# A change to a kernel

A Trainium2 kernel in raw Bass. Each change is traced through the code before it is run; then its result is given, and at the end why.

## The inputs

From the reference program:

~~~python
kernel_name = 'mk_conv_attn_hybrid_d2_conv_nchw768_r4_b6fe8a'
~~~

The reference program's inputs, by name, type and shape:

~~~text
x: float32 [4, 192, 16, 16]
L0_conv_w1: float32 [2, 8, 24, 24]
L0_conv_b1: float32 [2, 8, 24]
L0_conv_w2: float32 [2, 8, 24, 24]
L0_conv_b2: float32 [2, 8, 24]
L1_attn_w_qkv: float32 [192, 576]
L1_attn_b_qkv: float32 [576]
L1_attn_w_proj: float32 [192, 192]
L1_attn_b_proj: float32 [192]
L1_ffn_w_gate: float32 [192, 16]
L1_ffn_expert_bias: float32 [16]
L1_ffn_wg: float32 [16, 192, 384]
L1_ffn_wu: float32 [16, 192, 384]
L1_ffn_wd: float32 [16, 384, 192]
L1_ffn_swg: float32 [192, 384]
L1_ffn_swu: float32 [192, 384]
L1_ffn_swd: float32 [384, 192]
~~~

## The kernel

This version passes the check below. Parts that the changes do not touch are left out, as marked.

~~~python
from contextlib import ExitStack
import numpy as np
import concourse.bass as bass
from concourse import mybir
F32 = mybir.dt.float32
BF16 = mybir.dt.bfloat16
F16 = mybir.dt.float16
F32R = mybir.dt.float32r
I32 = mybir.dt.int32
U32 = mybir.dt.uint32
ALU = mybir.AluOpType
ACT = mybir.ActivationFunctionType
AX = mybir.AxisListType
B, C, H, W = 4, 192, 16, 16
N = H * W
TOK = B * N
NT = TOK // 128
CH = C // 2
WF = W // 2 + 1
MODES = H * WF
MA = 80
# ... lines 22 to 27 left out
HEADS, HD = 12, 16
QUAD = 4
QUADS = HEADS // QUAD
UNITS = 2 * QUADS
LEAD = 3
SPAN = B * UNITS
SCALE = HD ** -0.5
# ... lines 35 to 42 left out
assert 2 * TILES >= HALVES_MAX and 2 * TILES <= 64
assert SURE % 2 == 0 and TILES % 2 == 1
# ... lines 45 to 51 stand in the diff
assert BEFORE * GU <= E * GU - SPECTRAL
# ... lines 53 to 60 stand in the diff
    h, w = np.meshgrid(np.arange(H), np.arange(W), indexing="ij")
    k1, k2 = np.meshgrid(np.arange(H), np.arange(WF), indexing="ij")
    turn = (np.outer(h.ravel(), k1.ravel()) % H) / H + (np.outer(w.ravel(), k2.ravel()) % W) / W
    angle = 2 * np.pi * turn
    forward = np.concatenate([np.cos(angle), -np.sin(angle)], 1) / np.sqrt(N)
    twice = np.where((k2.ravel() == 0) | (k2.ravel() == W // 2), 1.0, 2.0)[:, None]
    real, imag = twice * np.cos(angle).T / np.sqrt(N), -twice * np.sin(angle).T / np.sqrt(N)
    order = np.arange(N).reshape(N // 4, 4).T.ravel()
    inverse = np.zeros((128, 3, N))
# ... lines 70 to 72 left out
    f = np.concatenate([
        forward.reshape(2, 128, 2 * MODES).transpose(1, 0, 2).reshape(128, -1),
        inverse.reshape(128, -1),
        np.eye(128),
        np.tile(np.arange(128), (128, 1)),
# ... lines 78 to 83 stand in the diff
    g = np.concatenate([before, np.ones((128, 128)), upto[:, :E]], 1)
    return f, g.astype(mybir.dt.np(BF16))
F_FWD = 0
F_INV = F_FWD + 2 * 2 * MODES
F_IDENT = F_INV + 3 * N
F_IOTA = F_IDENT + 128
# ... lines 90 to 96 stand in the diff
        def sb(name, shape, dt=F32):
            return ctx.enter_context(nc.sbuf_tensor(name, shape, dt))
# ... lines 99 to 102 left out
        cf = sb("cf", [128, F_ALL - F_IDENT])
        cb = sb("cb", [128, 256 + E], BF16)
        table = lambda start, end: cf[:, start - F_IDENT:end - F_IDENT]
        ident = table(F_IDENT, F_IOTA)
# ... lines 107 to 125 stand in the diff
        clipped = carve(2 * 2 * C).rearrange("p (s c) -> p s c", s=2)
        y_low = carve(B * 2 * C).rearrange("p (b q r c) -> p b q r c", b=B, q=GROUPS, r=2)
        y_high = carve(B * C).rearrange("p (b c) -> p b c", b=B)
        w2 = carve(GROUPS * 2 * GC).rearrange("p (q r o) -> p q r o", q=GROUPS, r=2)
        assert at[0] <= (E - LATE) * GU
# ... lines 131 to 136 left out
        assert at[0] == E * GU
        wgate = sb("wgate", [128, 2, E])
        carve(0, E * GU + 4 * (GU + DN) + 4 * TILE - 40 * N)
        assert at[0] >= (E - LATE) * GU
        qk_sb = carve(2 * QUADS * 2 * N).rearrange("p (s m n) -> p s m n", s=2 * QUADS, m=2)
        q_shifted = carve(QUADS * N).rearrange("p (s n) -> p s n", s=QUADS)
        negmax = carve(QUADS * 2 * 128).rearrange("p (s q f) -> p s q f", s=QUADS, q=2)
        v_sb = carve(2 * 2 * HEADS * 32).rearrange("p (s k h d) -> p s k h d", s=2, k=2, h=HEADS)
# ... lines 145 to 158 stand in the diff
        std = carve(NT)
# ... lines 160 to 170 stand in the diff
        xhat2 = carve(NT * C).rearrange("p (t c) -> p t c", t=NT)
        assert at[0] <= after_xT
        carve(0, after_xT)
        hid_s = carve(FC * 512).rearrange("p (f n) -> p f n", f=FC)
        silu_s = [carve(512) for _ in range(2)]
# ... lines 176 to 181 left out
        temporary = at[0]
# ... lines 183 to 206 left out
        xg = carve(2 * C, x_base + B * 2 * N).rearrange("p (s c) -> p s c", s=2)
# ... lines 208 to 210 left out
        assert at[0] <= after_xT
# ... lines 212 to 215 left out
        assert at[0] <= x_base
        y_back = carve(NT * TOPK * C, 0).rearrange("p (t k c) -> p t k c", t=NT, k=TOPK)
        out_T = carve(B * 2 * N).rearrange("p (b k n) -> p b k n", b=B, k=2)
# ... lines 219 to 221 left out
        bank = [grid[:, i, :] for i in range(QUAD)] + [ctx.enter_context(nc.psum_tensor(f"bank{i}", [128, 512], F32)) for i in range(QUAD, 8)]
        names = """ld_fwd ld_const ld_w1 ld_w2 ld_res ld_attn ld_qkv ld_shared ld_experts ld_late
# ... lines 224 to 230 stand in the diff
        padded_ready ended_ready is_part_ready is_tile_ready id_tile_ready expert_ready used_ready loop_act loop_dve pair_ready slot_pair_ready scattered slot_token_ready
        sg_done su_done silu_s_ready hid_s_ready shared_done shared_ready
        xg_done xgT_ready w_gu_ready w_gu_first w_dn_ready gate_up_done silu_ready hidden_ready hT_done hT_ready down_done y_out_ready
        mixed half_mixed outT_done outT_ready stored""".split()
        S = {n: sem(n) for n in names}
# ... lines 236 to 256 left out
        def max_banks(n):
            i = 0 if n == 0 else 2
            return slice(i, i + 2)
# ... lines 260 to 267 stand in the diff
                    yield bank[(3 * pair + b % 2) % 4][0:MA, 0:2 * C], y_low[0:MA, b].rearrange("p q r c -> p (q r c)")
# ... lines 269 to 272 left out
        def load_blocks(queue, dst, src, sem):
            for k in range(2):
                i, o = slice(BLK * k, BLK * k + BLK), slice(BLK * k, BLK * k + BLK)
                im = slice(IM + BLK * k, IM + BLK * k + BLK)
                block_k = src.rearrange("r (q k) i o -> k r i q o", k=2)[k]
                for r in range(2):
                    queue.dma_start(dst[i, :, r, o], block_k[r]).then_inc(sem, 16)
                    queue.dma_start(dst[im, :, 1 - r, o], block_k[r]).then_inc(sem, 16)
        @block.sync
        def _(sp):
            sp.dma_start(fwd, a["tables_f32"][:, F_FWD:F_INV].rearrange("p (k m) -> p k m", k=2)).then_inc(S["ld_fwd"], 16)
            for b in (1, 3):
                load_pixels(sp, b)
            sp.wait_ge(S["zeroed"], 3)
            load_blocks(sp, w2, a["w2"], S["ld_w2"])
            sp.dma_start(w2[GC:GC + 1, :, :, :], a["b2"].rearrange("r n o -> r (n o)").rearrange("r (q c) -> q r c", c=GC).unsqueeze(0)).then_inc(S["ld_w2"], 16)
            sp.dma_start(inv, a["tables_f32"][:, F_INV:F_IDENT].rearrange("p (k n) -> p k n", k=3)).then_inc(S["ld_const"], 16)
            sp.dma_start(cf[:, :], a["tables_f32"][:, F_IDENT:]).then_inc(S["ld_const"], 16)
# ... lines 291 to 301 stand in the diff
            sp.dma_start(bproj[:, :], a["b_proj"].partition_broadcast(128)).then_inc(S["ld_attn"], 16)
            sp.dma_start(wgate[0:CH, :, :], a["w_gate"].rearrange("(k p) n -> p k n", k=2)).then_inc(S["ld_attn"], 16)
            sp.dma_start(wgate[CH:CH + 1, 1, :], a["expert_bias"].unsqueeze(0)).then_inc(S["ld_attn"], 16)
            sg = shared_gu[0:CH, :].rearrange("p (k f) -> p k f", k=2)
            sp.dma_start(sg[:, :, 0:FF], a["swg"].rearrange("(k p) f -> p k f", k=2)).then_inc(S["ld_shared"], 16)
            sp.dma_start(sg[:, :, FF:], a["swu"].rearrange("(k p) f -> p k f", k=2)).then_inc(S["ld_shared"], 16)
            sp.dma_start(shared_dn[:, :].rearrange("p (k c) -> p k c", k=FC),
                         a["swd"].rearrange("(k p) c -> p k c", k=FC)).then_inc(S["ld_shared"], 16)
            def load_expert(e, sem):
                sp.dma_start(gu_e(e)[:, 0:FF], a["wg"][e][0:128, :]).then_inc(sem, 16)
                sp.dma_start(gu_e(e)[:, FF:2 * FF], a["wu"][e][C - 128:C, :]).then_inc(sem, 16)
                sp.dma_start(gu_e(e)[64:128, 2 * FF:], a["wg"][e][128:C, :]).then_inc(sem, 16)
                sp.dma_start(gu_e(e)[0:64, 2 * FF:], a["wu"][e][0:C - 128, :]).then_inc(sem, 16)
            for e in range(BEFORE):
                load_expert(e, S["ld_experts"])
            for e in range(E):
                sp.dma_start(dn_e(e).rearrange("p (k c) -> p k c", k=FC), a["wd"][e].rearrange("(k p) c -> p k c", k=FC)).then_inc(S["ld_experts"], 16)
            sp.wait_ge(S["tok_ready"], B)
            for e in range(BEFORE, E - LATE):
                load_expert(e, S["ld_late"])
            sp.wait_ge(S["st_done"], UNITS * B)
            for e in range(E - LATE, E):
                load_expert(e, S["ld_late"])
            sp.wait_ge(S["scattered"], 1)
            for t in range(NT):
                sp.dma_start(y_back[:, t].rearrange("p k c -> p (k c)"),
                             pair_rows[TOPK * TILE * t:TOPK * TILE * (t + 1), :].rearrange("(p k) c -> p (k c)", k=TOPK)).then_inc(back[t], 16)
            for b in range(B):
                sp.wait_ge(S["outT_ready"], b + 1)
                sp.dma_start(out[b].rearrange("(k p) h w -> p k (h w)", k=2), out_T[0:CH, b]).then_inc(S["stored"], 16)
            sp.wait_ge(S["stored"], 16 * B)
        @block.gpsimd
        def _(pool):
# ... lines 335 to 337 left out
            nc.gpsimd.memset(pix[:, :, 2 * C:], 0.0).then_inc(S["zeroed"], 1)
# ... lines 339 to 358 stand in the diff
            pool.wait_ge(S["is_tile_ready"], 1)
            nc.gpsimd.tensor_tensor(id_tile, is_tile, pair_id.unsqueeze(2).broadcast_to([128, NT * TOPK, 32]), ALU.mult).then_inc(S["id_tile_ready"], 1)
# ... lines 361 to 402 left out
        def _(act):
# ... lines 404 to 407 left out
            with nc.allow_non_contiguous_dma(reason="a bias per channel"):
                for r in range(2):
                    act.dma_start(b1[IM * r:IM * r + GC, :], a["b1"][r].rearrange("n o -> (n o)").rearrange("(q p) -> p q", p=GC)).then_inc(S["ld_w1"], 16)
            for b in range(B):
                act.wait_ge(S["spec_done"], 2 * b + 1)
                act.activation(spec[:, 0:2, b * MODES:(b + 1) * MODES],
                               bank[2 * b][:, 0:2 * MODES].rearrange("p (q m) -> p q m", q=2), ACT.Copy).then_inc(S["spec_act"], 1)
            act.wait_ge(S["ld_w1"], 10 * 16)
            for v in range(2 * GROUPS):
                bp, q = v // GROUPS, v % GROUPS
                act.wait_ge(S["hid_done"], v + 1)
                act.activation(hid[:, q, bp * 2 * MODES:(bp + 1) * 2 * MODES],
                               bank[4 + v % 4][:, 0:2 * MODES], ACT.Relu, bias=b1[:, q:q + 1]).then_inc(S["hid_ready"], 1)
            act.wait_ge(S["eps_set"], 1)
            act.activation(warm, eps_col, ACT.Sqrt)
            def token_major(s):
                pair, h = s // 2, s % 2
                act.wait_ge(S["tok_done"], s + 1)
                dst = tok[:, 4 * pair + h:4 * pair + h + 3:2, :].rearrange("p b (g i) -> p b g i", i=3)
                src = bank[s][:, 0:3 * 128].rearrange("p (i b g) -> p b g i", i=3, b=2)
                act.activation(dst, src, ACT.Copy).then_inc(S["tok_ready"], 1)
            def deviations(tiles, mv, std_sem):
                act.wait_ge(S[mv], tiles.stop)
# ... lines 431 to 442 stand in the diff
                act.wait_ge(S["v_done"], b + 1)
                if b >= 2:
                    act.wait_ge(S["pv_done"], QUADS * (b - 1))
                act.activation(v_sb[:, b % 2, :, :, 0:HD],
                               bank[7][:, 0:2 * C].rearrange("p (k h d) -> p k h d", k=2, d=HD), ACT.Copy).then_inc(S["v_ready"], 1)
            def tokens_for_experts(b):
                act.wait_ge(S["x2T_done"], b + 1)
                act.activation(x2T[0:CH, b, :, :], x2T_bank(b)[0:CH, :].rearrange("p (k n) -> p k n", k=2), ACT.Copy).then_inc(S["x2T_ready"], 1)
# ... lines 451 to 460 left out
            for s in range(2, 4):
# ... lines 462 to 467 stand in the diff
                xT_rows(b)
            queries_keys(2)
            values(0)
            for n in range(SPAN):
# ... lines 472 to 476 left out
                if n % 2 and (n + 5) // 2 < B * QUADS:
# ... lines 478 to 490 left out
            def columns(t, p):
# ... lines 492 to 494 left out
                act.activation(xgT[:, p], bank[5][:, 0:256].rearrange("p (k n) -> p k n", k=2), ACT.Copy).then_inc(S["xgT_ready"], 1)
            def expert(t, h):
                return act.value_load(expert_i[0:1, bass.ds(2 * t + h, 1)], min_val=0, max_val=E - 1)
            def down_weights(t, p):
                if not (isinstance(t, int) and t < 2):
                    act.wait_ge(S["down_done"], t - 1)
                for h in range(2):
                    act.activation(w_dn[:, p, h, :], dn_e(expert(t, h)), ACT.Copy).then_inc(S["w_dn_ready"], 1)
# ... lines 503 to 507 left out
            def hidden_columns(t):
# ... lines 509 to 511 left out
                act.activation(hiddenT, bank[4][:, 0:FF], ACT.Copy).then_inc(S["hT_ready"], 1)
# ... lines 513 to 525 left out
            act.activation(w_gu[:, 0, 1, :], gu_e(expert(0, 1)), ACT.Copy).then_inc(S["w_gu_first"], 1)
# ... lines 527 to 536 left out
            act.activation(ended_act, eps_col, ACT.Copy).then_inc(S["loop_act"], 1)
            for u in range(FC + 1, 2 * FC):
                shared_silu(u)
            for b in range(B):
                act.wait_ge(S["outT_done"], b + 1)
                act.activation(out_T[0:CH, b, :, :], bank[b][0:CH, :].rearrange("p (k n) -> p k n", k=2), ACT.Copy).then_inc(S["outT_ready"], 1)
        @block.vector
        def _(dve):
            vec = nc.vector
            vec.memset(eps_col, EPS).then_inc(S["eps_set"], 1)
            for b in range(B):
                dve.wait_ge(S["spec_done"], 2 * b + 2)
                vec.tensor_copy(spec[:, 2:4, b * MODES:(b + 1) * MODES],
                                bank[2 * b + 1][:, 0:2 * MODES].rearrange("p (q m) -> p q m", q=2)).then_inc(S["spec_dve"], 1)
                if b == 1:
# ... lines 552 to 569 stand in the diff
                dve.wait_ge(S["img_done"], z + 1)
                vec.tensor_tensor(img[:, pair, 384 * jj:384 * jj + 384], bank[4 + z][:, 0:384],
                                  x_res[:, pair, 384 * jj:384 * jj + 384], ALU.add).then_inc(S["img_ready"], 1)
# ... lines 573 to 579 left out
            def normal(tiles, dst, part, sem_std, sem_rstd, sem_out):
                dve.wait_ge(S[sem_std], part + 1)
                vec.reciprocal(rstd[:, tiles.start:tiles.stop], std[:, tiles.start:tiles.stop]).then_inc(S[sem_rstd], 1)
                dve.wait_ge(S[sem_rstd], part + 1)
# ... lines 584 to 589 stand in the diff
                    dve.wait_ge(S["bias_zeroed"], BIAS_SET)
                dve.wait_ge(S["smax_done"], n + 1)
                if pair == 0 and g >= QUADS:
                    dve.wait_ge(S["rT_done"], g - QUADS + 1)
                col = 64 * pair + HD
                vec.tensor_reduce(negmax[:, g % QUADS, :, col:col + 33:32].rearrange("p q h -> p h q"),
                                  grid[:, max_banks(n), :].rearrange("p h (q n) -> p h q n", q=2), AX.X, ALU.max, negate=True).then_inc(S["smax_ready"], 1)
            def shift_queries(g):
                dve.wait_ge(S["rT_done"], g + 1)
                if g >= QUADS:
                    dve.wait_ge(S["st_done"], 2 * (g - QUADS) + 2)
                vec.tensor_tensor(q_shifted[:, g % QUADS], bank[5][:, 0:N], qk_sb[:, g % (2 * QUADS), 0], ALU.add).then_inc(S["shift_ready"], 1)
            def normalise(quad):
                b, j = quad // QUADS, quad % QUADS
                pv = bank[6][:, 0:N]
# ... lines 605 to 607 left out
                vec.reciprocal(recip, by_query[:, HD::32]).then_inc(S["recip_ready"], 1)
                dve.wait_ge(S["recip_ready"], quad + 1)
                vec.transpose(den, recip.unsqueeze(2).broadcast_to([128, N // 32, 32])).then_inc(S["den_ready"], 1)
# ... lines 611 to 613 left out
                vec.tensor_tensor(o_sb[:, b % 2, j], pv, den, ALU.mult).then_inc(S["norm_ready"], 1)
            def add_attention(b):
                dve.wait_ge(S["proj_done"], b + 1)
                if b == 0:
                    dve.wait_ge(S["tok_b_ready"], 1)
                vec.tensor_tensor(tok[:, 2 * b:2 * b + 2, :], tok_b[:, 2 * b:2 * b + 2, :],
                                  bank[7][:, 0:2 * C].rearrange("p (h c) -> p h c", h=2), ALU.add).then_inc(S["attn_ready"], 1)
            for z in range(3):
                add_input(z)
            for half in range(2):
                statistics(HALVES[half], "stats_ready", "mv_ready", lambda t: dve.wait_ge(S["tok_ready"], 2 * (t // 4) + t % 2 + 1))
# ... lines 625 to 632 stand in the diff
                b, u = n // UNITS, n % UNITS
                if n % 2 and n + 1 < SPAN:
# ... lines 635 to 648 left out
            def shared_hidden(u):
# ... lines 650 to 653 left out
                vec.tensor_tensor(hid_s[:, u % FC, :], silu_s[u % 2], bank[shared_banks(u)[1]][:, :], ALU.mult).then_inc(S["hid_s_ready"], 1)
            def shared_rows(u):
                dve.wait_ge(S["shared_done"], u + 1)
                vec.tensor_tensor(tok_b[:, 2 * u:2 * u + 2, :], tok[:, 2 * u:2 * u + 2, :],
                                  bank[7 - u % 2][:, 0:2 * C].rearrange("p (h c) -> p h c", h=2), ALU.add).then_inc(S["shared_ready"], 1)
# ... lines 659 to 707 left out
            vec.tensor_tensor(is_tile, iota[:, 0:32].unsqueeze(1).broadcast_to([128, pairs, 32]),
                              tile_f.unsqueeze(2).broadcast_to([128, pairs, 32]), ALU.is_equal).then_inc(S["is_tile_ready"], 1)
            vec.tensor_tensor(is_part, iota.unsqueeze(1).broadcast_to([128, pairs, 128]),
                              part_f.unsqueeze(2).broadcast_to([128, pairs, 128]), ALU.is_equal).then_inc(S["is_part_ready"], 1)
# ... lines 712 to 714 left out
            vec.tensor_scalar(pair_i, numbers, 1.0, -1.0, ALU.max, ALU.add).then_inc(S["pair_ready"], 1)
# ... lines 716 to 719 left out
            vec.tensor_scalar(spare, numbers, 0.0, spare_row, ALU.is_equal, ALU.mult).then_inc(S["pair_ready"], 1)
            dve.wait_ge(S["pair_ready"], 2)
            vec.scalar_tensor_tensor(slot_pair, numbers, -1.0, spare, ALU.add, ALU.add).then_inc(S["slot_pair_ready"], 1)
# ... lines 723 to 727 left out
            def hidden_rows(t, p):
# ... lines 729 to 732 left out
                vec.tensor_tensor(hidden[:, p, :], silu[:, p, :], bank[2 + p][:, 0:FF], ALU.mult).then_inc(S["hidden_ready"], 1)
# ... lines 734 to 765 left out
            def mix(t):
                a, b = (tok, tok_b) if t < NT // 2 else (tok_b, tok)
                dve.wait_ge(back[t], 16)
                vec.scalar_tensor_tensor(a[:, t, :], y_back[:, t, 0, :], weight[:, t, 0:1], b[:, t, :], ALU.mult, ALU.add).then_inc(S["half_mixed"], 1)
                dve.wait_ge(S["half_mixed"], t + 1)
                vec.scalar_tensor_tensor(b[:, t, :], y_back[:, t, 1, :], weight[:, t, 1:2], a[:, t, :], ALU.mult, ALU.add).then_inc(S["mixed"], 1)
# ... lines 772 to 782 left out
        def _(pe):
            mm, tr = nc.tensor.matmul, nc.tensor.transpose
# ... lines 785 to 811 left out
            for u, (dst, _) in enumerate(spectrum_units()):
# ... lines 813 to 816 left out
                for q in range(GROUPS):
                    if k < 2:
                        m = (2 * pair + k) * MODES
                        last = mm(dst[:, 2 * q * GC:2 * (q + 1) * GC], hid[:, q, m:m + MA], w2[:, q, :, :], start=True, stop=True)
                    else:
                        for bb in range(2):
                            m = (2 * pair + bb) * MODES + MA
                            for r in range(2):
                                last = mm(dst[IM * r:IM * r + MB, bb * C + q * GC:bb * C + (q + 1) * GC], hid[:, q, m:m + MB],
                                          w2[:, q, r, :], start=True, stop=True)
                last.then_inc(S["y_done"], 1)
            pe.wait_ge(S["ld_const"], 2 * 16)
            def inverse(z):
# ... lines 830 to 833 left out
                for j in range(2):
                    for k in range(3):
                        for bb in range(2):
                            b, rows = 2 * pair + bb, slice(0, 128 if k == 1 else MA)
                            y = y_high[:, b, :] if k == 1 else y_low[0:MA, b, :, k // 2, :]
                            last = mm(bank[4 + z][64 * bb:64 * bb + 64, j * C:(j + 1) * C], inv[rows, k, (2 * jj + j) * 64:(2 * jj + j) * 64 + 64],
                                      y, start=(k == 0), stop=(k == 2))
                last.then_inc(S["img_done"], 1)
            def token_major(s):
# ... lines 843 to 846 left out
                for i in range(3):
                    last = tr(bank[s][:, 128 * i:128 * i + 128], img[:, pair, 256 * i + 128 * h:256 * i + 128 * h + 128], ident)
                last.then_inc(S["tok_done"], 1)
            def xhat_T(b):
# ... lines 851 to 890 stand in the diff
                        pe.wait_ge(S["smax_ready"], n)
                for h in range(2):
                    rows = slice(64 * pair + 32 * h, 64 * pair + 32 * h + 32)
                    last = mm(grid[:, max_banks(n).start + h, qh * N:qh * N + N], qk_sb[rows, g % (2 * QUADS), 0, 128 * qh:128 * qh + 128],
                              qk_sb[rows, g % (2 * QUADS), 1, :], start=True, stop=True)
                if qh == 1:
# ... lines 897 to 905 stand in the diff
                last.then_inc(S["rT_done"], 1)
            def pair_scores(n, kh):
                g, pair = n // 2, n % 2
                if kh == 0:
                    pe.wait_ge(S["shift_ready"], g + 1)
                    if n == SPAN - 2:
                        pe.wait_ge(S["smax_ready"], SPAN)
# ... lines 913 to 916 left out
                for h in range(2):
                    rows = slice(64 * pair + 32 * h, 64 * pair + 32 * h + 32)
                    last = mm(grid[:, score_banks(n).start + h, kh * N:kh * N + N], qk_sb[rows, g % (2 * QUADS), 1, 128 * kh:128 * kh + 128],
                              q_shifted[rows, g % QUADS, :], start=True, stop=True)
                if kh == 1:
                    last.then_inc(S["st_done"], 1)
            def attend(quad):
                b, j, s = quad // QUADS, quad % QUADS, quad % 2
                pe.wait_ge(S["exp_ready"], 2 * quad + 2)
                if j == 0:
                    pe.wait_ge(S["v_ready"], b + 1)
                if quad:
                    pe.wait_ge(S["norm_ready"], quad)
                for kh in range(2):
                    for h in range(QUAD):
                        last = mm(bank[6][32 * h:32 * h + 32, 0:N], v_sb[:, b % 2, kh, QUAD * j + h, :], probs[:, s, h, kh, :],
                                  start=(kh == 0), stop=(kh == 1))
                last.then_inc(S["pv_done"], 1)
            def project_out(b):
                pe.wait_ge(S["norm_ready"], QUADS * (b + 1))
                if b == 0:
                    pe.wait_ge(S["ld_attn"], 8 * 16)
                pe.wait_ge(S["v_ready"], min(b + 2, B))
                if b:
                    pe.wait_ge(S["attn_ready"], b)
                for h in range(2):
                    for j in range(QUADS):
                        last = mm(bank[7][:, h * C:(h + 1) * C], o_sb[:, b % 2, j, 128 * h:128 * h + 128], wproj[:, j, :],
                                  start=(j == 0), stop=(j == QUADS - 1))
# ... lines 946 to 951 left out
            for b in range(2):
# ... lines 953 to 958 stand in the diff
                pair_for_max(0, qh)
# ... lines 960 to 968 left out
            for n in range(SPAN):
# ... lines 970 to 972 left out
                for part in range(2):
                    pair_scores(n, part)
                for part in range(2 if n + LEAD < SPAN else 0):
                    pair_for_max(n + LEAD, part)
# ... lines 977 to 982 left out
                if n % 2 and (n + 5) // 2 < B * QUADS:
                    project_qk((n + 5) // 2)
            def shared_gate_up(u):
                half, f = u // FC, u % FC
                for m in range(2):
                    for b in range(2):
                        for k in range(2):
                            last = mm(bank[shared_banks(u)[m]][:, b * N:(b + 1) * N],
# ... lines 991 to 1010 left out
            def base():
                pe.wait_ge(S["padded_ready"], 1)
                rank = bank[5][:, 0:NT * E].rearrange("p (t e) -> p t e", t=NT)
                mm(rank, padded[0:E, :], before[0:E, 0:E].unsqueeze(1).broadcast_to([E, NT, E]), start=False, stop=True,
                   skip_group_check=True).then_inc(S["base_done"], 1)
                mm(bank[4][0:E, 384:448], upto, padded[0:E, 0:64], start=True, stop=True).then_inc(S["end_done"], 1)
            def slot_tokens():
                pe.wait_ge(S["ended_ready"], 1)
                mm(bank[4][0:1, 448:512], ones[0:E, 0:1], ended[0:E, :], start=True, stop=True)
                pe.wait_ge(S["is_part_ready"], 1)
                pe.wait_ge(S["id_tile_ready"], 1)
                for s in range(NT * TOPK):
                    last = mm(bank[5][:, 128:160], is_part[:, s, :], id_tile[:, s, :], start=(s == 0), stop=(s == NT * TOPK - 1))
                last.then_inc(S["inv_done"], 1)
            def tokens_for_experts(b):
# ... lines 1026 to 1028 left out
                for k in range(2):
                    for h in range(2):
                        last = tr(x2T_bank(b)[0:CH, 256 * k + 128 * h:256 * k + 128 * h + 128], xhat2[:, 2 * b + h, k * CH:(k + 1) * CH], ident)
                last.then_inc(S["x2T_done"], 1)
            def gate_logits(tiles):
                for t in tiles:
                    for k in range(2):
                        last = mm(bank[4][:, t * E:(t + 1) * E], x2T[:, t // 2, k, 128 * (t % 2):128 * (t % 2) + 128],
                                  wgate[:, k, :], start=(k == 0), stop=(k == 1))
                last.then_inc(S["logits_done"], 1)
            pe.wait_ge(S["w_zeroed"], 5)
            pe.wait_ge(S["ld_shared"], 3 * 16)
            pe.wait_ge(S["ld_attn"], 8 * 16)
            attend(3 * B - 1)
            for b in range(2):
                tokens_for_experts(b)
# ... lines 1045 to 1050 stand in the diff
            tokens_for_experts(B - 1)
            pe.wait_ge(S["x2T_ready"], B)
# ... lines 1053 to 1068 left out
            def tokens_T(t, p, half):
# ... lines 1070 to 1072 left out
                tr(bank[5][:, 0:128], xg[:, p, 0:128], ident)
                tr(bank[5][:, 128:256], xg[:, p, C - 128:C], ident).then_inc(S["xg_done"], 1)
# ... lines 1075 to 1086 left out
            def gate_up_tail(p):
                for m in range(2):
                    rows = slice(64 - 64 * m, 128 - 64 * m)
# ... lines 1090 to 1160 left out
    arrays.update(tables_f32=tables[0], tables_bf16=tables[1])
# ... lines 1162 to 1165 left out
~~~

## The check

Each version is built for the chip and then run in the instruction-level simulator with its race detector on. The run must end, and the outputs must be finite and agree with the reference within bounds. A version can fail by a data race, a semaphore race, a deadlock, NaN or inf, wrong values, a read of memory that it has not written, or a refusal by the build. The simulator fills memory that was never written with NaN and refuses most reads of bytes that still belong to an earlier tile. The race detector takes semaphore waits and drains, with what follows from them, as order. Queue order serves between TensorE's matmuls and transposes, except in the row-tile case below; on another engine it does not order a compute instruction's write after an earlier compute instruction's read, whatever the distance. It also counts as data races, when nothing orders them, two engines on one PSUM bank and 32-partition quadrant, reads included; two matmuls from different row tiles of one tiling mode into one bank and quadrant; and two Pool instructions in which different Q7 cores both read or both write the same 16 partitions, the cores being counted from each operand's start partition. A wait on an engine's compute instruction covers its earlier compute instructions. Most reads of SBUF or PSUM bytes last written under another tensor's name are refused, padding included.

## Change 1, to the kernel above

~~~diff
--- before.py
+++ after.py
@@ -45,7 +45,7 @@
 SGU = 2 * 2 * FF
 GU = 2 * FF + FF
 DN = FC * C
-MAIN = 37856
+MAIN = 37696
 LATE = 3
 BEFORE = 3
 SPECTRAL = 2 * 2 * 768 + 3 * N + 4 * C + 3 * B * C + GROUPS * 2 * GC + 2 * GROUPS * B * MODES + B * (2 * C + IM - GC) + GROUPS * 129 + 4 * MODES
@@ -53,8 +53,8 @@
 EPS = 1e-5
 HALVES = (range(0, NT // 2), range(NT // 2, NT))
 NORM_PARTS = (range(0, NT - 2), range(NT - 2, NT))
-QK = 2 * QUADS * 128
-WQ = QK + C
+QK = QUADS * 128
+WQ = 3 * QK + 2 * C
 BIAS_SET = 4
 MEMBER_STEP = 5 + 2 * NT + 3
 def constants():
@@ -78,6 +78,7 @@
         TOPK * (p[:, None] + 128 * np.repeat(np.arange(NT), TOPK)[None, :]) + np.arange(NT * TOPK)[None, :] % TOPK + 1,
         np.tile(HALF * np.arange(64), (128, 1)),
         TOK * TOPK + 1 + p[:, None],
+        (p[:, None] % 32 == HD) * 1.0,
     ], 1).astype(np.float32)
     before = (p[:, None] < p[None, :]) * 1.0
     upto = (p[:, None] <= p[None, :]) * 1.0
@@ -90,7 +91,8 @@
 F_PAIR = F_IOTA + 128
 F_TILE0 = F_PAIR + NT * TOPK
 F_SPARE = F_TILE0 + 64
-F_ALL = F_SPARE + 1
+F_ONE = F_SPARE + 1
+F_ALL = F_ONE + 1
 def program(nc, a, out):
     ctx = ExitStack()
     with ctx:
@@ -107,19 +109,25 @@
         iota = table(F_IOTA, F_PAIR)
         pair_id = table(F_PAIR, F_TILE0)
         tile_start = table(F_TILE0, F_SPARE)[0:E, :]
-        spare_row = table(F_SPARE, F_ALL)
+        spare_row = table(F_SPARE, F_ONE)
+        one_row = table(F_ONE, F_ALL)
         before, ones, upto = cb[:, 0:128], cb[:, 128:256], cb[0:E, 256:256 + E]
         down_all = sb("down_all", [128, E * DN])
         shared_gu = sb("shared_gu", [128, SGU])
         shared_dn = sb("shared_dn", [128, DN])
         tok = sb("tok", [128, NT, C])
         tok_b = sb("tok_b", [128, NT, C])
+        with nc.sbuf_tensor("rounded", [128, MAIN], F32R) as rounded:
+            pass
         main = sb("main", [128, MAIN])
         at = [0]
         def carve(cols, start=None):
             at[0] = (at[0] if start is None else start) + cols
             assert at[0] <= MAIN, at[0]
             return main[:, at[0] - cols:at[0]]
+        def carve_r(cols):
+            carve(cols)
+            return rounded[:, at[0] - cols:at[0]]
         img = carve(2 * 768, E * GU - SPECTRAL).rearrange("p (q f) -> p q f", q=2)
         x_res = carve(2 * 768).rearrange("p (q f) -> p q f", q=2)
         inv = carve(3 * N).rearrange("p (k n) -> p k n", k=3)
@@ -145,14 +153,13 @@
         probs_flat = carve(2 * 8 * N)
         x_base = at[0]
         assert x_base == E * GU + 4 * (GU + DN) + 4 * TILE
-        xT = carve(B * 2 * N).rearrange("p (b k n) -> p b k n", b=B, k=2)
-        wqkv = carve(2 * WQ).rearrange("p (k n) -> p k n", k=2)
-        carve(128)
+        xT = [carve_r(B * 2 * N).rearrange("p (b k n) -> p b k n", b=B, k=2) for _ in range(2)]
         after_xT = at[0]
         probs = probs_flat.rearrange("p (s h k n) -> p s h k n", s=2, h=QUAD, k=2)
         o_sb = carve(2 * 3 * N).rearrange("p (s j n) -> p s j n", s=2, j=3)
         by_query = carve(N)
         recip = carve(N // 32)
+        v_bias_rows = o_sb[:, 0].rearrange("p j n -> p (j n)")[:, 0:QUADS * 128].rearrange("p (j n) -> p j n", j=QUADS)
         den = carve(N)
         stats = carve(NT * 6).rearrange("p (t s) -> p t s", t=NT)
         meanvar = carve(NT * 2).rearrange("p (t s) -> p t s", t=NT)
@@ -160,11 +167,17 @@
         rstd = carve(NT)
         eps_col = sb("eps_col", [128, 1])[:, :]
         warm = sb("warm", [128, 1])[:, :]
+        qk_bias = sb("qk_bias", [128, 2 * QUADS])[:, :]
+        v_bias = sb("v_bias", [128, QUADS])[:, :]
         ended_act = sb("ended_act", [128, 1])[:, :]
         ended_dve = sb("ended_dve", [128, 1])[:, :]
-        wqk_raw = carve(2 * 2 * C).rearrange("p (k n) -> p k n", k=2)
-        xhat = carve(NT * C).rearrange("p (t c) -> p t c", t=NT)
-        carve(0, MAIN - 4 * C)
+        w_raw = carve(5 * C).rearrange("p (m n) -> p m n", m=5)
+        w_all = [carve_r(WQ) for _ in range(2)]
+        w_qk = [w[:, 0:3 * QK].rearrange("p (m n) -> p m n", m=3) for w in w_all]
+        w_v = [w[:, 3 * QK:].rearrange("p (m n) -> p m n", m=2) for w in w_all]
+        xhat = probs_flat[:, 0:NT * C].rearrange("p (t c) -> p t c", t=NT)
+        carve(0, MAIN - 5 * C)
+        bproj_all = carve(C)
         wproj = carve(3 * C).rearrange("p (j n) -> p j n", j=3)
         bproj = carve(C)
         x2T = carve(B * 2 * N, x_base).rearrange("p (b k n) -> p b k n", b=B, k=2)
@@ -224,7 +237,7 @@
         zeroed w_zeroed w_spread bias_zeroed eps_set negated
         spec_done spec_act spec_dve hid_done hid_ready y_done y_clipped y_ready img_done img_ready
         tok_done tok_ready tok_b_ready stats_ready mv_ready std_ready rstd_ready xhat_ready
-        xT_done xT_ready qk_done v_done qk_ready v_ready smax_done smax_ready rT_done shift_ready
+        xT_done xT_ready xT_low bias_ready v_bias_ready v_bias_done out_bias_ready qk_done v_done qk_ready v_ready smax_done smax_ready rT_done shift_ready
         st_done exp_ready pv_done by_query_ready recip_ready den_ready norm_ready proj_done attn_ready
         stats2 mv2 std2 rstd2 xhat2_ready xhat2_stored x2T_done x2T_ready
         logits_done exp_logit_ready route rank_done count_done base_done end_done inv_done
@@ -260,8 +273,8 @@
         def score_banks(n):
             i = 2 if n == SPAN - 2 else 0
             return slice(i, i + 2)
-        def qk_bank(m):
-            return bank[5 if m == 1 else 4]
+        def qk_bank(part):
+            return bank[4 + part][:, 0:N]
         def spectrum_units():
             for pair in range(2):
                 for b in range(2 * pair, 2 * pair + 2):
@@ -291,11 +304,19 @@
             sp.dma_start(cb[:, :], a["tables_bf16"]).then_inc(S["ld_attn"], 16)
             sp.dma_start(x_res, a["x"].rearrange("b c h w -> (b c h w)")
                          .rearrange("(q p f) -> p q f", q=2, p=128)).then_inc(S["ld_res"], 16)
-            sp.wait_ge(S["w_zeroed"], 4)
-            sp.dma_start(wqk_raw[0:CH, :, :], a["w_qkv"][:, 0:2 * C].rearrange("(k p) n -> p k n", k=2)).then_inc(S["ld_qkv"], 16)
-            sp.dma_start(wqk_raw[CH:CH + 1, 1, :], a["b_qkv"][0:2 * C].unsqueeze(0)).then_inc(S["ld_qkv"], 16)
-            sp.dma_start(wqkv[0:CH, :, QK:], a["w_qkv"][:, 2 * C:].rearrange("(k p) n -> p k n", k=2)).then_inc(S["ld_qkv"], 16)
-            sp.dma_start(wqkv[CH:CH + 1, 1, QK:], a["b_qkv"][2 * C:].unsqueeze(0)).then_inc(S["ld_qkv"], 16)
+            sp.wait_ge(S["w_zeroed"], 6)
+            for part, cols in ((0, slice(0, C)), (3, slice(2 * C, 3 * C))):
+                sp.dma_start(w_raw[:, part, :], a["w_qkv"][0:128, cols]).then_inc(S["ld_qkv"], 16)
+            sp.dma_start(w_raw[:, 1, :], a["w_qkv"][C - 128:C, C:2 * C]).then_inc(S["ld_qkv"], 16)
+            sp.dma_start(w_raw[64:128, 2, :], a["w_qkv"][128:C, 0:C]).then_inc(S["ld_qkv"], 16)
+            sp.dma_start(w_raw[0:64, 2, :], a["w_qkv"][0:C - 128, C:2 * C]).then_inc(S["ld_qkv"], 16)
+            sp.dma_start(w_raw[64:128, 4, :], a["w_qkv"][128:C, 2 * C:3 * C]).then_inc(S["ld_qkv"], 16)
+            with nc.allow_non_contiguous_dma(reason="a bias per row"):
+                for r in range(4):
+                    sp.dma_start(qk_bias[32 * r:32 * r + HD, :],
+                                 a["b_qkv"][0:2 * C].rearrange("(j r d) -> r d j", r=4, d=HD)[r]).then_inc(S["ld_qkv"], 16)
+                    sp.dma_start(v_bias[32 * r:32 * r + HD, :],
+                                 a["b_qkv"][2 * C:3 * C].rearrange("(j r d) -> r d j", r=4, d=HD)[r]).then_inc(S["ld_qkv"], 16)
             for r in range(4):
                 sp.dma_start(wproj[32 * r:32 * r + HD, :, :],
                              a["w_proj"].rearrange("(j r d) n -> r d j n", r=4, d=HD)[r]).then_inc(S["ld_attn"], 16)
@@ -339,20 +360,27 @@
             pool.wait_ge(S["zeroed"], 4)
             nc.gpsimd.memset(b1[32:IM, :], 1.0).then_inc(S["zeroed"], 1)
             pool.wait_ge(S["zeroed"], 5)
-            nc.gpsimd.memset(wqkv, 0.0).then_inc(S["w_zeroed"], 1)
+            nc.gpsimd.memset(qk_bias, 0.0).then_inc(S["w_zeroed"], 1)
+            nc.gpsimd.memset(v_bias, 0.0).then_inc(S["w_zeroed"], 1)
+            nc.gpsimd.memset(w_raw[:, 4, :], 0.0).then_inc(S["w_zeroed"], 1)
             nc.gpsimd.memset(wproj, 0.0).then_inc(S["w_zeroed"], 1)
             nc.gpsimd.memset(wgate[:, :, :], 0.0).then_inc(S["w_zeroed"], 1)
-            pool.wait_ge(S["w_zeroed"], 3)
-            nc.gpsimd.memset(wqkv[CH:CH + 1, 1, QK // 2 + HD:QK:32], 1.0).then_inc(S["w_zeroed"], 1)
+            pool.wait_ge(S["w_zeroed"], 5)
             nc.gpsimd.memset(shared_gu[CH:, :], 0.0).then_inc(S["w_zeroed"], 1)
-            pool.wait_ge(S["w_zeroed"], 5)
-            for i, (part, value) in enumerate(((xT[CH:, :, :, :], 0.0), (xT[CH:CH + 1, :, 1, :], 1.0), (negmax, 0.0), (v_sb, 1.0))):
+            pool.wait_ge(S["w_zeroed"], 6)
+            for i, (part, value) in enumerate(((w_qk[0].bitcast(F32), 0.0), (w_qk[1].bitcast(F32), 0.0), (negmax, 0.0), (v_sb, 1.0))):
                 nc.gpsimd.memset(part, value).then_inc(S["bias_zeroed"], 1)
                 pool.wait_ge(S["bias_zeroed"], i + 1)
+            pool.wait_ge(S["out_bias_ready"], 1)
             pool.wait_ge(S["tok_ready"], B)
             pool.wait_ge(S["ld_attn"], 8 * 16)
             nc.gpsimd.tensor_tensor(tok_b[:, :, :], tok[:, :, :],
-                                    bproj[:, :].unsqueeze(1).broadcast_to([128, NT, C]), ALU.add).then_inc(S["tok_b_ready"], 1)
+                                    bproj_all[:, :].unsqueeze(1).broadcast_to([128, NT, C]), ALU.add).then_inc(S["tok_b_ready"], 1)
+            pool.wait_ge(S["v_done"], B)
+            pool.wait_ge(S["qk_done"], B * QUADS)
+            nc.gpsimd.memset(x2T[CH:, :, :, :], 0.0).then_inc(S["bias_zeroed"], 1)
+            pool.wait_ge(S["bias_zeroed"], BIAS_SET + 1)
+            nc.gpsimd.memset(x2T[CH:CH + 1, :, 1, :], 1.0).then_inc(S["bias_zeroed"], 1)
             for t in range(NT):
                 pool.wait_ge(S["xhat2_ready"], t + 1)
                 pool.dma_start(xhat_rows[128 * t:128 * t + 128, :], xhat2[:, t, :]).then_inc(S["xhat2_stored"], 16)
@@ -431,12 +459,15 @@
                 act.activation(std[:, tiles.start:tiles.stop], meanvar[:, tiles.start:tiles.stop, 1], ACT.Sqrt, bias=eps_col).then_inc(S[std_sem], 1)
             def xT_rows(b):
                 act.wait_ge(S["xT_done"], b + 1)
-                act.activation(xT[0:CH, b, :, :], bank[4 + b][0:CH, :].rearrange("p (k n) -> p k n", k=2), ACT.Copy).then_inc(S["xT_ready"], 1)
+                act.activation(xT[0][:, b, :, :], bank[4 + b][:, :].rearrange("p (k n) -> p k n", k=2), ACT.Copy).then_inc(S["xT_ready"], 1)
             def queries_keys(m):
                 act.wait_ge(S["qk_done"], m + 1)
                 if m >= 2 * QUADS:
                     act.wait_ge(S["st_done"], 2 * (m - 2 * QUADS) + 2)
-                act.activation(qk_sb[:, m % (2 * QUADS)], qk_bank(m)[:, :].rearrange("p (m n) -> p m n", m=2), ACT.Copy).then_inc(S["qk_ready"], 1)
+                for part in range(2):
+                    j = part * QUADS + m % QUADS
+                    act.activation(qk_sb[:, m % (2 * QUADS), part], qk_bank(part), ACT.Identity, bias=qk_bias[:, j:j + 1],
+                                   scale=1.0 if part else SCALE).then_inc(S["qk_ready"], 1)
             def values(b):
                 if b == 0:
                     act.wait_ge(S["bias_zeroed"], BIAS_SET)
@@ -462,6 +493,7 @@
                 token_major(s)
             deviations(HALVES[1], "mv_ready", "std_ready")
             act.activation(warm, eps_col, ACT.Exp)
+            act.wait_ge(S["bias_ready"], 2)
             for m in range(2):
                 queries_keys(m)
             for b in range(2, B):
@@ -552,18 +584,28 @@
                     for w, loaded, count in ((w1, "ld_w1", 10), (w2, "ld_w2", 9)):
                         dve.wait_ge(S[loaded], 16 * count)
                         vec.tensor_scalar(w[IM:, :, 0, :], w[IM:, :, 0, :], -1.0, None, ALU.mult).then_inc(S["negated"], 1)
-            dve.wait_ge(S["ld_qkv"], 4 * 16)
-            for part, scale in ((0, SCALE), (1, 1.0)):
-                for k in range(2):
-                    rows = slice(0, CH + k)
-                    vec.tensor_scalar(wqkv[rows, k, part * QK // 2:(part + 1) * QK // 2].rearrange("p (h d) -> p h d", d=32)[:, :, 0:HD],
-                                      wqk_raw[rows, k, part * C:(part + 1) * C].rearrange("p (h d) -> p h d", d=HD), scale, None, ALU.mult).then_inc(S["w_spread"], 1)
+            dve.wait_ge(S["ld_qkv"], 14 * 16)
+            dve.wait_ge(S["bias_zeroed"], 2)
+            def slots(w):
+                return w.rearrange("p m (h d) -> p m h d", d=32)[:, :, :, 0:HD]
+            raw_qk = w_raw[:, 0:3, :].rearrange("p m (h d) -> p m h d", d=HD)
+            for m in range(3):
+                vec.tensor_copy(slots(w_qk[0])[:, m], raw_qk[:, m]).then_inc(S["w_spread"], 1)
+            vec.tensor_copy(w_v[0], w_raw[:, 3:5, :]).then_inc(S["w_spread"], 1)
+            dve.wait_ge(S["w_spread"], 4)
+            for m in range(3):
+                vec.scalar_tensor_tensor(slots(w_qk[1])[:, m], raw_qk[:, m], 1.0, slots(w_qk[0])[:, m].bitcast(F32), ALU.mult, ALU.subtract).then_inc(S["w_spread"], 1)
+            vec.scalar_tensor_tensor(w_v[1], w_raw[:, 3:5, :], 1.0, w_v[0].bitcast(F32), ALU.mult, ALU.subtract).then_inc(S["w_spread"], 1)
             for u, (v, dst) in enumerate(spectrum_units()):
                 dve.wait_ge(S["y_done"], u + 1)
                 c = clipped[0:v.shape[0], u % 2]
                 vec.tensor_scalar(c, v, LAMBDA, -LAMBDA, ALU.min, ALU.max).then_inc(S["y_clipped"], 1)
                 dve.wait_ge(S["y_clipped"], u + 1)
                 vec.tensor_tensor(dst, v, c, ALU.subtract).then_inc(S["y_ready"], 1)
+            dve.wait_ge(S["ld_const"], 2 * 16)
+            vec.tensor_scalar(qk_bias[:, 0:QUADS], qk_bias[:, 0:QUADS], SCALE, None, ALU.mult).then_inc(S["bias_ready"], 1)
+            vec.tensor_scalar(qk_bias[:, QUADS:], qk_bias[:, QUADS:], one_row, None, ALU.add).then_inc(S["bias_ready"], 1)
+            vec.tensor_copy(v_bias_rows, v_bias.unsqueeze(2).broadcast_to([128, QUADS, 128])).then_inc(S["v_bias_ready"], 1)
             dve.wait_ge(S["ld_res"], 16)
             def add_input(z):
                 pair, jj = z // 2, z % 2
@@ -584,6 +626,10 @@
                 for t in tiles:
                     vec.tensor_scalar(dst[:, t, :], tok[:, t, :], meanvar[:, t, 0:1], rstd[:, t:t + 1],
                                       ALU.subtract, ALU.mult).then_inc(S[sem_out], 1)
+            def xT_lows(b):
+                dve.wait_ge(S["xT_ready"], b + 1)
+                vec.tensor_tensor(xT[1][:, b, :, :], bank[4 + b][:, :].rearrange("p (k n) -> p k n", k=2),
+                                  xT[0][:, b, :, :].bitcast(F32), ALU.subtract).then_inc(S["xT_low"], 1)
             def maxima(n):
                 g, pair = n // 2, n % 2
                 if n == 0:
@@ -625,8 +671,15 @@
                 normal(HALVES[half], xhat, half, "std_ready", "rstd_ready", "xhat_ready")
                 if half == 0:
                     add_input(3)
+                    for b in range(2):
+                        xT_lows(b)
+            dve.wait_ge(S["v_bias_done"], 1)
+            dve.wait_ge(S["ld_attn"], 8 * 16)
+            vec.tensor_tensor(bproj_all[:, :], bank[7][:, 0:C], bproj, ALU.add).then_inc(S["out_bias_ready"], 1)
             for n in range(2):
                 maxima(n)
+            for b in range(2, B):
+                xT_lows(b)
             shift_queries(0)
             maxima(2)
             for n in range(SPAN):
@@ -851,40 +904,56 @@
                 if b == 2:
                     pe.wait_ge(S["img_ready"], 4)
                 pe.wait_ge(S["xhat_ready"], 2 * b + 2)
+                if b == 3:
+                    pe.wait_ge(S["out_bias_ready"], 1)
                 for k in range(2):
                     for h in range(2):
-                        last = tr(bank[4 + b][0:CH, 256 * k + 128 * h:256 * k + 128 * h + 128], xhat[:, 2 * b + h, k * CH:(k + 1) * CH], ident)
+                        last = tr(bank[4 + b][:, 256 * k + 128 * h:256 * k + 128 * h + 128], xhat[:, 2 * b + h, k * (C - 128):k * (C - 128) + 128], ident)
                 last.then_inc(S["xT_done"], 1)
+            def mm3(dst, w, x, first=True, last=True):
+                mm(dst, w(0), x(0), start=first, stop=False)
+                mm(dst, w(0), x(1), start=False, stop=False)
+                return mm(dst, w(1), x(0), start=False, stop=last)
             def project_qk(m):
                 b, g = m // QUADS, m % QUADS
+                cols = slice(128 * g, 128 * g + 128)
                 if m == 0:
-                    pe.wait_ge(S["bias_zeroed"], 2)
-                    pe.wait_ge(S["w_spread"], 4)
-                if m < 2:
-                    pe.wait_ge(S["xT_ready"], m + 1)
+                    pe.wait_ge(S["w_spread"], 8)
+                    pe.wait_ge(S["xT_low"], 2)
                 else:
-                    pe.wait_ge(S["xT_ready"], b + 1)
-                    pe.wait_ge(S["qk_ready"], 1 if m == 2 else m)
+                    pe.wait_ge(S["xT_low"], b + 1)
+                    pe.wait_ge(S["qk_ready"], 2 * m)
+                if m >= 3:
+                    pe.wait_ge(S["shift_ready"], m - 1)
                 for part in range(2):
-                    cols = slice(part * QK // 2 + 128 * g, part * QK // 2 + 128 * g + 128)
-                    for k in range(2):
-                        last = mm(qk_bank(m)[:, part * N:part * N + N], wqkv[:, k, cols], xT[:, b, k, :], start=(k == 0), stop=(k == 1))
+                    mm3(qk_bank(part), lambda i: w_qk[i][:, part, cols], lambda i: xT[i][:, b, part, :], True, False)
+                for w, x in ((0, 0), (0, 1), (1, 0)):
+                    for part in range(2):
+                        rows = slice(64 - 64 * part, 128 - 64 * part)
+                        last = mm(qk_bank(part), w_qk[w][rows, 2, cols], xT[x][rows, b, 1 - part, :], start=False, stop=(w == 1))
                 last.then_inc(S["qk_done"], 1)
             def project_v(b):
                 if b == 0:
-                    pe.wait_ge(S["xT_ready"], B)
+                    pe.wait_ge(S["xT_low"], B)
                 elif b == 1:
                     pe.wait_ge(S["v_ready"], 1)
                 else:
                     pe.wait_ge(S["attn_ready"], b - 1)
                 for h in range(2):
-                    for k in range(2):
-                        last = mm(bank[7][:, h * C:(h + 1) * C], xT[:, b, k, 128 * h:128 * h + 128], wqkv[:, k, QK:WQ], start=(k == 0), stop=(k == 1))
+                    cols = slice(128 * h, 128 * h + 128)
+                    mm3(bank[7][:, h * C:(h + 1) * C], lambda i: xT[i][:, b, 0, cols], lambda i: w_v[i][:, 0, :], True, False)
+                    last = mm3(bank[7][:, h * C:(h + 1) * C], lambda i: xT[i][64:128, b, 1, cols], lambda i: w_v[i][64:128, 1, :], False, True)
                 last.then_inc(S["v_done"], 1)
+            def out_bias():
+                pe.wait_ge(S["v_bias_ready"], 1)
+                pe.wait_ge(S["ld_attn"], 8 * 16)
+                for j in range(QUADS):
+                    last = mm(bank[7][:, 0:C], v_bias_rows[:, j, :], wproj[:, j, :], start=(j == 0), stop=(j == QUADS - 1))
+                last.then_inc(S["v_bias_done"], 1)
             def pair_for_max(n, qh):
                 g, pair = n // 2, n % 2
                 if qh == 0:
-                    pe.wait_ge(S["qk_ready"], g + 1)
+                    pe.wait_ge(S["qk_ready"], 2 * g + 2)
                     if n < 2:
                         pe.wait_ge(S["tok_ready"], 2 * n + 2)
                     else:
@@ -897,9 +966,8 @@
                     last.then_inc(S["smax_done"], 1)
             def maxima_rows(g):
                 pe.wait_ge(S["smax_ready"], 2 * g + 2)
-                if g == 0:
-                    pe.wait_ge(S["qk_ready"], 2)
-                else:
+                pe.wait_ge(S["qk_ready"], 2 * min(g + 2 if g else 3, B * QUADS))
+                if g:
                     pe.wait_ge(S["shift_ready"], g)
                 for qh in range(2):
                     last = tr(bank[5][:, 128 * qh:128 * qh + 128], negmax[:, g % QUADS, qh, :], ident)
@@ -953,6 +1021,7 @@
                 xhat_T(b)
             for s in range(2, 4):
                 token_major(s)
+            out_bias()
             for m in range(2):
                 project_qk(m)
             for qh in range(2):
@@ -1045,6 +1114,7 @@
             project_out(B - 1)
             tokens_for_experts(2)
             pe.wait_ge(S["x2T_ready"], 2)
+            pe.wait_ge(S["bias_zeroed"], BIAS_SET + 2)
             shared_gate_up(0)
             pe.wait_ge(S["x2T_ready"], B - 1)
             gate_logits(NORM_PARTS[0])
~~~

### Trace

**Step 1, the hunks in order.**
- `MAIN` 37856 to 37696.
- `QK` 768 to 384, `WQ` = 3*384+384 = 1536.
- One table column is added: `F_ONE`, `one_row`.
- `rounded` (F32R) is laid where `main` goes, with `carve_r`.
- `xT` becomes two rounded copies; `v_bias_rows` lies on `o_sb` slot 0; `qk_bias`, `v_bias`, `w_raw`, `w_all` and `bproj_all` are new; `xhat` moves onto `probs_flat`.
- Semaphores are added. `qk_bank(part)` is bank 4 or 5, columns 0:256.
- SP: 14 `ld_qkv` loads.
- Pool: new memsets, the `bproj_all` read, `x2T` border memsets.
- ACT: 128-row `xT` copies, biased Q/K evacuation.
- DVE: high/low weight split, bias preparation, `xT_lows`, `bproj_all`.
- PE: 128-channel transposes, `mm3`, `out_bias`, changed waits.

**Step 2, space.** Old `xT`+`wqkv`+128 is 2048+1920+128 = 4096; new is 2*2048 = 4096, so `after_xT` stays put. The tail `MAIN - 5*C` holds 192+576+192 = 960 = 5*C, exact. Outside `main`, the additions are 1+6+3 columns against 160 removed, so the total falls by about 600 bytes before padding. Does `w_all` run into the tail? After `after_xT`: 1536+256+8+256+48+16+8+8 = 2136, plus 960, plus 3072 = 6168. The pairs view in `y_back` gives `TILE` = 128. With `FF` = 384 and `E` = 16, values the layout suggests but left-out lines fix, `x_base` is 25856 and the end is 29952+6168 = 36120, below 36736.

**Step 3, names.** `rounded` shares bytes with `main`. Who writes each F32R byte before PE reads? `w_qk` is memset through `.bitcast(F32)` of the rounded view, then the slots are filled; `w_v` is written whole; `xT[0]` is written by ACT on all 128 rows and `xT[1]` by DVE on all 128 rows. `w_raw` is `main`: part 2 gets rows 64:128 and 0:64, and part 4 has its memset plus rows 64:128. So the `[128]`-row copies read only written bytes. Later `x2T` is read as `main`: ACT writes rows 0:96 and Pool now writes rows 96:128.

**Step 4, load counts.** `w_zeroed`: `qk_bias`, `v_bias`, `w_raw`, `wproj`, `wgate` make 5, `shared_gu` makes 6. SP waits 6 before all `ld_qkv`, `ld_attn` (wproj, wgate) and `ld_shared` loads. PE's old `wait_ge(S["w_zeroed"], 5)` does not cover `shared_gu`, but the `ld_shared` wait beside it does, as SP issued those after 6. `ld_qkv`: 2+1+1+1+1+8 = 14, which matches. `ld_attn`: cb, four wproj, bproj, two wgate = 8.

**Step 5, channel arithmetic.** Transpose k=1 starts at column 64, so `xT[..,1]` holds channels 64..191. Q: part 0 uses rows 0..127 with copy 0; the tail uses `w[64:128, 2]` (rows 128..191) with copy 1 rows 64:128 (channels 128..191). K: part 1 uses rows 64..191 with copy 1; the tail uses `w[0:64, 2]` (rows 0..63) with copy 0 rows 0:64. V: rows 0..127, then `w_v[64:128, 1]` with channels 128..191. Each channel is counted once. `mm3` gives hi*hi, hi*lo, lo*hi; the dropped lo*lo is tiny.

**Step 6, accumulation and row tiles.** Each group has start on its first matmul only. In the Q/K tail bank 4 always gets row tile 64 and bank 5 row tile 0, so no bank sees two row tiles of the 64-row mode. Bank 7 sees only row tile 64. V's second half clears bank 7's bits with its start, after the first half is finished; the PSUM page of the Trainium skill says data stays. That is harmless.

**Step 7, biases.** Q is `SCALE*x + SCALE*b`, as DVE scales `qk_bias[:, 0:3]`. K gets +1 at rows with p%32 == 16, where weights are zero: that replaces the old ones row. Q's row 16 is 0 before the shift. ACT waits `bias_ready` 2. The V bias passes through softmax, whose weights sum to one, so b_v times w_proj joins `bproj`; rows 32r+d match in `v_bias` and `wproj`, other rows being zero. Broadcasting down 128 columns gives every token the same row.

**Step 8, bank 7.** Out_bias writes it after `token_major(2..3)`, which needs the image of pair 1, hence `add_input(3)`; that wait sits in a left-out line. DVE reads after `v_bias_done`; `xhat_T(3)` waits `out_bias_ready`; ACT reads, then DVE by `xT_ready`; `project_v(0)` waits `xT_low` 4. No two engines meet.

**Step 9, banks 4 and 5.** `qk_ready` now rises by 2 for each m. m=1 waits 2, m=2 waits 4, m=11 waits 22. `maxima_rows(0)` waits 6 (m=0..2 evacuated), g=1 waits 6, g=9 waits 22, g=10 and 11 wait 24. m=3 waits `shift_ready` 2, that is, shifts 0 and 1; at n=1 the rows of g=1 should already be issued. m=11 at n=17 waits 10, shifts 0..9. Could this cycle? It needs `maxima_rows(0)` after `project_qk(2)` and `maxima_rows((n+1)/2)` before `project_qk((n+5)//2)`. Those calls except the last are left out; ACT's order `queries_keys(2)`, `values(0)` and the DVE order agree with that.

**Step 10, DVE order.** `xT_lows(0,1)` come after half 0's normalisation, which PE and ACT need for `xT_rows`; then half 1 needs `token_major(2,3)`, before `out_bias` on PE. `maxima(1)` precedes `xT_lows(2)`, so `pair_for_max(1)` must precede `project_v(0)`; its line is left out and nothing printed contradicts it. `bias_zeroed` 2 needs no DVE work.

**Step 11, reused bytes.** `xhat` on `probs_flat`: PE's transposes end before scores, hence before exp writes. `v_bias_rows` on `o_sb`: DVE waited `v_bias_done` before any normalise. `xhat2` on `xT[1]`: `project_out(b)` waits `v_ready` b+2, so the last V projection is finished before attention of b=2 is added, and QK projection 11 is issued at n=17. Pool's `x2T` border waits `v_done` 4 and `qk_done` 12, orders its two memsets, and PE waits `BIAS_SET + 2` before `shared_gate_up(0)`. The bytes of `w_raw` and `w_all` are overwritten only in phases behind PE's projections.

**Step 12, legality.** `bproj_all` and `xT_lows` each have one PSUM input; every DVE operand that the change adds starts at partition 0; Pool touches no PSUM; F32R outputs come from ACT and DVE writes. The F32 memset of an F32R operand holds only zero; the Trainium skill does not say whether the builder objects.

**Step 13, weighing.** No printed line gives a fault. The riskiest new access is bank 5 shared by K projections and transposed maxima, closed by `pe.wait_ge(S["shift_ready"], m - 1)` and `2 * min(g + 2 if g else 3, B * QUADS)`. Remaining doubt is a hidden call order and the F32R build check. The forecast is a pass.

Verdict before the run: it passes the check (chance of passing: 77 in 100).

### Result

The version passed the check. It also gave the right result on a Trainium2 chip.

## Why change 1 passed

A near version failed with a data race:

~~~text
PsumBankConflict: PSUM bank conflict (core 0): DVE READ(bank5) and the earlier PE WRITE(bank5) both use PSUM bank 5, partitions 0-31, and nothing orders them: the earlier instruction is PE instruction #283 and engine DVE is only synchronized with PE instructions through #271.
Prior Instruction I-2618 :  PE Matmult out=[dt.float32@bank5_set:[[512, 128], [1, 256]]] in=[dt.float32r@rounded_set+26624:[[37696, 128], [1, 256]], dt.float32r@rounded_set+33432:[[37696, 128], [1, 128]]] start_tensor_calc=True stop_tensor_calc=False tile_size=(128, 128) tile_position=(0, 0) 
[cut]
~~~

From that version to this one:

~~~diff
--- before.py
+++ after.py
@@ -925,5 +925,5 @@
                     pe.wait_ge(S["qk_ready"], 2 * m)
                 if m >= 3:
-                    pe.wait_ge(S["shift_ready"], m - 2)
+                    pe.wait_ge(S["shift_ready"], m - 1)
                 for part in range(2):
                     mm3(qk_bank(part), lambda i: w_qk[i][:, part, cols], lambda i: xT[i][:, b, part, :], True, False)
~~~

The easiest place to break is PSUM bank 5. It holds the K projection, and it also holds the transposed maxima that `shift_queries(g)` reads. `project_qk(3)` runs at n=1. The wait counts place `maxima_rows(1)` before it: `maxima_rows(1)` needs `qk_ready` 6, while its successor needs 8. `project_qk(3)` must therefore wait until shifts 0 and 1 have read bank 5. `pe.wait_ge(S["shift_ready"], m - 1)` gives 2; in general it covers shifts 0 to m-2.

The near version's `m - 2` gives 1, so shift 1 may still be reading. Its message fits. The moving operand at 26624 is 768 past `x_base` 25856, which is `xT[0]`, b=1, part 1. The stationary operand at 33432 is 384 past `w_all[0]` at 33048, which is part 1, g=0. That makes it the first K matmul of `project_qk(3)`. The DVE read is likely `shift_queries(1)`; the message does not name that instruction.

The deciding rule is in the message, and in the PSUM page of the Trainium skill: two engines on one bank and quadrant need an order. In the other direction, `maxima_rows` waits for `qk_ready`, so ACT has evacuated K before the transposes overwrite it.

The trace in hindsight. The forecast was right. Step 9 decided it: it named bank 5 and the correct wait, with m=3 waiting for `shift_ready` 2 and m=11 waiting for 10. The near message's offsets confirm the layout that step 2 inferred, `x_base` 25856 and the weights at 33048. Steps 8, 9, 10 and 11 rested partly on left-out lines; the pass shows no deadlock or reported race from that hidden call order. It also settles step 12's doubt whether the build accepts zero memsets through `bitcast(F32)` ahead of float32r reads.

To carry over. When a change moves a matmul output into a PSUM bank that another engine still reads for an earlier item, list the last read issued before each new write and check that the wait count includes that read, at the first trip and the last.
